# A change to a kernel

A Trainium2 kernel in Tile. Each change is traced through the code before it is run; then its result is given, and at the end why.

## The inputs

From the reference program:

~~~python
kernel_name = 'mk_adaln_d1_jaxref_r4_6d898b'
~~~

The reference program's inputs, by name, type and shape:

~~~text
L0_attn_x: float32 [2, 2048, 256]
L0_attn_qkv_w: float32 [768, 256]
L0_attn_qkv_b: float32 [768]
L0_attn_proj_w: float32 [256, 256]
L0_attn_proj_b: float32 [256]
L0_ffn_gate_w: float32 [8, 256]
L0_ffn_gate_b: float32 [8]
L0_ffn_expert_bias: float32 [8]
L0_ffn_w1: float32 [8, 256, 1024]
L0_ffn_b1: float32 [8, 1024]
L0_ffn_w2: float32 [8, 1024, 256]
L0_ffn_b2: float32 [8, 256]
L0_c: float32 [2, 256]
L0_wmod: float32 [256, 1536]
~~~

## The kernel

This version passes the check below.

~~~python
from contextlib import ExitStack
import numpy as np
import concourse.bass as bass
import concourse.tile as tile
from concourse import mybir
from concourse.bass import ds, ts
from concourse.masks import make_identity
from concourse._compat import with_exitstack
F32 = mybir.dt.float32
F32R = mybir.dt.float32r
I32 = mybir.dt.int32
AF = mybir.ActivationFunctionType
ALU = mybir.AluOpType
AX = mybir.AxisListType
NOSYNC = mybir.DependencyInfo(mybir.DependencyClass.NoSync, mybir.DependencyReason.DATA)
PSUM = bass.MemoryType.PSUM
DRAM = bass.MemoryType.DRAM
P = 128
B, N, C = 2, 2048, 256
H, D = 16, 16
NC2 = C // P
QB = 512
NQB = N // QB
TB = QB // P
NKT = N // P
NG = 4
KD = D + 1
KS = 3 * D
E, FF = 8, 1024
NF = FF // P
NTOK = B * N
NTT = NTOK // P
NEARLY = NTOK - 2 * QB
SOME = NEARLY // P - E + 1
SOME_PAIRS = -(-(SOME - E) // 2)
PAIRS = -(-(NTT - SOME - E) // 2)
SINGLES = NTT + E - 1 - SOME - 2 * PAIRS
W1ROW = NC2 * FF + NF
W2ROW = NF * C + C
NOBODY = 2.0 * NTOK
EPS = 1e-5
SCALE = D**-0.5
LEAD = 20
@with_exitstack
def adaln_block_kernel(ctx: ExitStack, tc: tile.TileContext, d: dict, out: bass.AP):
    nc = tc.nc
    def dram(shape, name):
        return dpool.tile(shape, F32, tag=name, name=name)
    dpool = ctx.enter_context(tc.tile_pool(name="scratch", bufs=1, space=DRAM))
    kd = [dram([H, 2, D // 2, 2, N], f"kd{b}") for b in range(B)]
    qd = [dram([H, 2, D // 2, 2, N], f"qd{b}") for b in range(B)]
    vd = [dram([NG, P, NKT, 4 * KD], f"vd{b}") for b in range(B)]
    hx = [dram([n, 2 * C], f"hx{n}") for n in (NEARLY, NTOK)]
    perm = dram([E * NTOK, 1], "perm")
    const = ctx.enter_context(tc.tile_pool(name="const", bufs=1))
    def ctile(shape, name, dtype=F32, pool=const):
        return pool.tile(shape, dtype, tag=name, name=name)
    cT = ctile([P, NC2, B], "cT")
    nc.sync.dma_start(out=cT, in_=d["cT"])
    ident = ctile([P, P], "ident")
    make_identity(nc, ident)
    mhalf = ctile([P, TB], "mhalf")
    nc.gpsimd.memset(mhalf, -0.5)
    xsrc = d["x"].rearrange("(i t p) c -> i p t c", t=TB, p=P)
    mods = ctile([P, 2, NC2, B], "mods")
    sb_row = [ctile([P, C], f"sb{b}") for b in range(B)]
    cb_row = [ctile([P, C], f"cb{b}") for b in range(B)]
    gapb = [ctile([P, C], f"gapb{b}") for b in range(B)]
    gb0 = ctile([P, C], "gb0")
    gbd = ctile([P, C], "gbd")
    cum = ctile([P, E], "cum")
    nc.gpsimd.memset(cum, 0.0)
    gw = ctile([P, NC2, E], "gw")
    gbias = ctile([P, 2, E], "gbias")
    ebase = ctile([P, E], "ebase")
    tri = ctile([P, P], "tri")
    ones = ctile([P, P], "ones")
    nc.gpsimd.memset(ones, 1.0)
    tokid = ctile([P, NTT], "tokid")
    rev = ctile([P, E], "rev")
    ap_ = ctx.enter_context(tc.tile_pool(name="attn_w", bufs=1))
    wk1 = ctx.enter_context(tc.tile_pool(name="work1", bufs=1))
    wk2 = ctx.enter_context(tc.tile_pool(name="work2", bufs=2))
    wk3 = ctx.enter_context(tc.tile_pool(name="work3", bufs=3))
    wk4 = ctx.enter_context(tc.tile_pool(name="work4", bufs=4))
    ptp = ctx.enter_context(tc.tile_pool(name="pt", bufs=8))
    ps_s = ctx.enter_context(tc.tile_pool(name="ps_s", bufs=3, space=PSUM))
    ps_m = ctx.enter_context(tc.tile_pool(name="ps_m", bufs=3, space=PSUM))
    ps_av = ctx.enter_context(tc.tile_pool(name="ps_av", bufs=1, space=PSUM))
    ps_w = ctx.enter_context(tc.tile_pool(name="ps_w", bufs=1, space=PSUM))
    prep = ExitStack()
    pr1 = prep.enter_context(tc.tile_pool(name="prep1", bufs=1))
    pr2 = prep.enter_context(tc.tile_pool(name="prep2", bufs=2))
    pr4 = prep.enter_context(tc.tile_pool(name="prep4", bufs=4))
    def atile(shape, name, dtype=F32):
        return ap_.tile(shape, dtype, tag=name, name=name)
    start_turn = [0]
    starting = [True]
    def wtile(name, shape=(P, QB)):
        if starting[0]:
            start_turn[0] += 1
            pool, tag = ((ps_w, "w"), (ps_s, "s"), (ps_m, "m"))[start_turn[0] % 3]
        else:
            pool, tag = ps_w, "w"
        return pool.tile(list(shape), F32, tag=tag, name=name)
    av = ps_av.tile([P, QB], F32, tag="av", name="av")
    nc.vector.memset(av, 0.0)
    def ptile(shape, name):
        return pr1.tile(shape, F32, tag=name, name=name)
    wqk = ptile([P, NC2, 4, P], "wqk")
    bqk = ptile([P, 4], "bqk")
    wv = ptile([P, NC2, C], "wv")
    vtmp = ptile([P, NG, TB, 4, KD], "vtmp")
    pwg = [atile([P, NC2, C], f"pwg{b}") for b in range(B)]
    kst = [atile([P, 2, N], f"kst{i}", F32R) for i in range(2)]
    vst = [atile([P, NKT, 4, KD], f"vst{i}") for i in range(2)]
    qst = [atile([P, 2, 2, QB], f"qst{i}", F32R) for i in range(3)]
    nmx = atile([P, P], "nmx")
    for i in range(3):
        if i < 2:
            (nc.gpsimd if i else nc.vector).memset(kst[i].bitcast(F32), 1.0)
        nc.gpsimd.memset(qst[i].bitcast(F32), 0.0)
    nc.gpsimd.memset(vtmp[:, :, :, :, D:KD].rearrange("p g t j o -> p (g t) (j o)"), 1.0)
    nc.gpsimd.memset(nmx, 0.0)
    wcol = wk1.tile([P, NC2, 2 * C], F32, tag="T", name="wcol")
    wsrc = d["wmod"].rearrange("(k p) m -> p k m", p=P)
    nc.scalar.dma_start(out=wcol, in_=wsrc[:, :, 0 : 2 * C])
    xin, css = {}, {}
    def load_x(i, key):
        xin[key] = wk3.tile([P, TB, C], F32, tag="x", name="x")
        nc.sync.dma_start(out=xin[key], in_=xsrc[i])
    def load_cs(blk):
        css[blk] = pr2.tile([P, 2, QB], F32, tag="cs", name="cs")
        nc.sync.dma_start(out=css[blk], in_=d["cs"][:, :, ts(blk, QB)])
    load_x(0, ("x", 0))
    nc.scalar.dma_start(out=wqk, in_=d["wqk"])
    nc.scalar.dma_start(out=bqk, in_=d["bqk"])
    load_cs(0)
    load_x(1, ("x", 1))
    nc.scalar.dma_start(out=wv, in_=d["wv"])
    load_cs(1)
    load_x(2, ("x", 2))
    load_x(3, ("x", 3))
    sc = ctile([P, NC2, B], "sc")
    nc.scalar.activation(sc, cT, AF.Exp, scale=-1.0)
    nc.vector.tensor_scalar_add(sc, sc, 1.0)
    nc.vector.reciprocal(sc, sc)
    nc.vector.tensor_mul(sc, cT, sc)
    pm = wtile("pm", (P, 2, NC2, B))
    for i in range(2):
        for ch in range(NC2):
            for k in range(NC2):
                nc.tensor.matmul(
                    pm[:, i, ch, :], wcol[:, k, ds(i * C + ch * P, P)], sc[:, k, :],
                    start=(k == 0), stop=(k == NC2 - 1),
                )
    nc.vector.tensor_copy(mods[:, 0], pm[:, 0])
    nc.vector.tensor_scalar_add(mods[:, 1], pm[:, 1], 1.0)
    def mod_rows():
        wrow = wk1.tile([P, NC2, 4 * C], F32, tag="dd", name="wrow")
        nc.sync.dma_start(out=wrow, in_=wsrc[:, :, 2 * C :])
        pw = wk1.tile([P, NC2, C], F32, tag="ot", name="pw")
        nc.sync.dma_start(out=pw, in_=d["pw"])
        pb = ptile([P, C], "pb")
        nc.sync.dma_start(out=pb, in_=d["pb"].partition_broadcast(P))
        vbT = ptile([P, NC2], "vbT")
        nc.sync.dma_start(out=vbT, in_=d["vbT"])
        scb = wk1.tile([P, NC2, B, P], F32, tag="T", name="scb")
        nc.gpsimd.tensor_copy(scb, sc.unsqueeze(3).to_broadcast([P, NC2, B, P]))
        vbb = ptile([P, NC2, P], "vbb")
        nc.gpsimd.tensor_copy(vbb, vbT.unsqueeze(2).to_broadcast([P, NC2, P]))
        for dst, name in ((gw, "gw"), (tri, "tri"), (tokid, "tokid")):
            nc.sync.dma_start(out=dst, in_=d[name])
        for dst, name in ((ebase, "ebase"), (rev, "rev")):
            nc.sync.dma_start(out=dst, in_=d[name].partition_broadcast(P))
        nc.sync.dma_start(out=gbias[:, 0, :], in_=d["gate_b"].partition_broadcast(P))
        nc.sync.dma_start(out=gbias[:, 1, :], in_=d["expert_bias"].partition_broadcast(P))
        yield
        for b in range(B):
            for kind in range(4):
                pg = wtile("pg", (P, C))
                for k in range(NC2):
                    nc.tensor.matmul(
                        pg, scb[:, k, b, :], wrow[:, k, ts(kind, C)],
                        start=(k == 0), stop=(k == NC2 - 1),
                    )
                if kind in (0, 3):
                    g = ptile([P, C], "g") if kind == 0 else (gb0, gbd)[b]
                    sgn = ptile([P, C], "sgn")
                    mag = ptile([P, C], "mag")
                    nc.vector.tensor_copy(g, pg)
                    nc.vector.tensor_scalar(sgn, g, 0.0, 2.0, ALU.is_ge, ALU.mult)
                    nc.vector.tensor_scalar_add(sgn, sgn, -1.0)
                    nc.vector.tensor_scalar(mag, g, -1.0, None, ALU.mult)
                    nc.vector.tensor_tensor(mag, mag, g, ALU.max)
                    nc.vector.tensor_scalar(mag, mag, 0.25, None, ALU.max)
                    nc.vector.tensor_mul(g, sgn, mag)
                    if kind == 0:
                        nc.gpsimd.tensor_tensor(
                            pwg[b], pw, g.unsqueeze(1).to_broadcast([P, NC2, C]), ALU.mult
                        )
                        nc.gpsimd.tensor_tensor(gapb[b], pb, g, ALU.mult)
                        yield
                        pv = wtile("pv", (P, C))
                        for k in range(NC2):
                            nc.tensor.matmul(
                                pv, vbb[:, k, :], pwg[b][:, k, :],
                                start=(k == 0), stop=(k == NC2 - 1),
                            )
                        nc.vector.tensor_tensor(gapb[b], gapb[b], pv, ALU.add)
                elif kind == 1:
                    nc.vector.tensor_copy(sb_row[b], pg)
                else:
                    nc.vector.tensor_scalar_add(cb_row[b], pg, 1.0)
                yield
        nc.gpsimd.tensor_tensor(gbd, gbd, gb0, ALU.subtract)
        nobody = ptile([P, E * NTT], "sgn")
        nc.gpsimd.memset(nobody, NOBODY)
        nc.sync.dma_start(out=perm.rearrange("(p r) o -> p (r o)", p=P), in_=nobody)
    scattered = {}
    def scatter(key, **args):
        one = nc.gpsimd.indirect_dma_start(**args).ins
        for other in scattered.setdefault(key, []):
            tc.declare_no_dep(one, other, reason="different rows")
        scattered[key].append(one)
    def stats(src):
        st = wk2.tile([P, TB, 6], F32, tag="st", name="st")
        mv = wk2.tile([P, TB, 2], F32, tag="mv", name="mv")
        rstd = wk2.tile([P, TB], F32, tag="rstd", name="rstd")
        shift = wk2.tile([P, TB], F32, tag="shift", name="shift")
        for t in range(TB):
            nc.vector.bn_stats(st[:, t, :], src(t))
            nc.vector.bn_aggr(mv[:, t, :], st[:, t, :])
            yield
        nc.gpsimd.tensor_scalar(rstd, mv[:, :, 1], EPS, None, ALU.add)
        nc.gpsimd.tensor_tensor(rstd, rstd, mhalf, ALU.pow)
        nc.vector.scalar_tensor_tensor(
            shift, mv[:, :, 0], -1.0, rstd, ALU.mult, ALU.mult
        )
        yield
        return shift, rstd
    def hat(eng, dst, src, shift, rstd, t):
        if eng is nc.scalar:
            eng.activation(
                dst, src, AF.Identity, bias=shift[:, t : t + 1], scale=rstd[:, t : t + 1]
            )
        else:
            eng.tensor_scalar(
                dst, src, rstd[:, t : t + 1], shift[:, t : t + 1], ALU.mult, ALU.add
            )
    def layernorm1(b, key, h, engines):
        x = xin.pop(key)
        shift, rstd = yield from stats(lambda t: x[:, t, :])
        for t in range(TB):
            hat(engines[t], x[:, t, :], x[:, t, :], shift, rstd, t)
            if t % 2:
                yield
        yield
        for ch in range(NC2):
            p = wtile("ln_t")
            for t in range(TB):
                nc.tensor.transpose(p[:, ts(t, P)], x[:, t, ts(ch, P)], ident)
            nc.scalar.activation(
                h[:, ch, :], p, AF.Identity,
                bias=mods[:, 0, ch, b : b + 1], scale=mods[:, 1, ch, b : b + 1],
            )
            yield
    def rope(h, kind, blk, dst):
        cs = css[blk]
        parts = []
        for eo in range(2):
            p = wtile("qk")
            for k in range(NC2):
                nc.tensor.matmul(
                    p, wqk[:, k, 2 * kind + eo, :], h[:, k, :],
                    start=(k == 0), stop=(k == NC2 - 1),
                )
            t = pr2.tile([P, 2, QB], F32, tag=f"t{eo}", name="t")
            for trig in range(2):
                nc.vector.scalar_tensor_tensor(
                    t[:, trig, :], p, bqk[:, 2 * kind + eo : 2 * kind + eo + 1], cs[:, trig, :],
                    ALU.add, ALU.mult,
                )
            parts.append(t)
            yield
        r, o = parts
        nc.gpsimd.tensor_tensor(r[:, 0, :], r[:, 0, :], o[:, 1, :], ALU.subtract)
        nc.gpsimd.tensor_tensor(r[:, 1, :], r[:, 1, :], o[:, 0, :], ALU.add)
        yield
        hi = pr2.tile([P, 2, QB], F32R, tag="hi", name="hi")
        nc.scalar.copy(hi, r)
        yield
        nc.gpsimd.tensor_tensor(r, r, hi.bitcast(F32), ALU.subtract)
        for l, part in enumerate((hi.bitcast(F32), r)):
            nc.sync.dma_start(out=dst[:, l, :, :, ts(blk, QB)], in_=part)
            yield
    def values(b, h, blk):
        for half in range(2):
            p = wtile("v", (P, 2, C))
            for t in range(2):
                for k in range(NC2):
                    nc.tensor.matmul(
                        p[:, t, :], h[:, k, ts(2 * half + t, P)], wv[:, k, :],
                        start=(k == 0), stop=(k == NC2 - 1),
                    )
            for t in range(2):
                nc.scalar.copy(
                    vtmp[:, :, 2 * half + t, :, 0:D],
                    p[:, t, :].rearrange("p (g j d) -> p g j d", g=NG, j=4),
                )
            yield
        nc.sync.dma_start(
            out=vd[b][:, :, ts(blk, TB), :].rearrange("g p t c -> p g (t c)"),
            in_=vtmp.rearrange("p g t j d -> p g (t j d)"),
        )
        yield
    def load_k(b, g, cols=slice(0, N)):
        k = kst[(b * NG + g) % 2]
        for j in range(2):
            s = kd[b].rearrange("h l d e n -> h l (d e) n")[4 * g + j : 4 * g + 4 : 2, :, :, cols]
            for i, l in enumerate((0, 0, 1)):
                (nc.scalar if starting[0] and j else nc.sync).dma_start(
                    out=k[ds(64 * j + D * i, D), :, cols].bitcast(F32),
                    in_=s[:, l].rearrange("p e n -> e p n"),
                )
    def load_v(b, g):
        nc.sync.dma_start(
            out=vst[(b * NG + g) % 2].rearrange("p t j d -> p t (j d)"), in_=vd[b][g]
        )
    def load_q(u):
        b, g, qb = units[u]
        for j in range(2):
            s = qd[b].rearrange("h l d e n -> h l (d e) n")[
                4 * g + j : 4 * g + 4 : 2, :, :, ts(qb, QB)
            ]
            for i, l in enumerate((0, 1, 0)):
                (nc.scalar if starting[0] and j else nc.sync).dma_start(
                    out=qst[u % 3][ds(64 * j + D * i, D), j].bitcast(F32),
                    in_=s[:, l].rearrange("p e n -> e p n"),
                )
    units = [(b, g, qb) for b in range(B) for g in range(NG) for qb in range(NQB)]
    NU = len(units)
    mxs = {}
    before = []
    def queue(one):
        if before:
            tc.add_manual_dep(one.ins, before[0].name, NOSYNC, reason="order")
        before[:] = [one.ins]
    HEADS = [(0, 0), (0, 1), (1, 0), (1, 1)]
    def max_mm(u, s, c):
        q, k = qst[u % 3], kst[u // NQB % 2]
        kc, qt = s // 4, s % 4
        p, j = HEADS[c]
        pm = ps_m.tile([P, QB], F32, tag="m", name="pm")
        one = nc.tensor.matmul(
            pm, q[0 : P - 1, j, p, ts(qt, P)], k[0 : P - 1, p, ts(kc, QB)],
            start=True, stop=True,
        )
        queue(one)
        nc.vector.tensor_reduce(mxs[u][:, 2 * j + p, qt, kc : kc + 1], pm, AX.X, ALU.max)
    def gather_max(u):
        nc.vector.tensor_reduce(
            nmx[:, 0:16].unsqueeze(2), mxs.pop(u).rearrange("p c t k -> p (c t) k"),
            AX.X, ALU.max, negate=True,
        )
    def set_shift(u):
        p = wtile("mt", (P, P))
        nc.tensor.transpose(p, nmx, ident)
        nt = wk2.tile([16, P], F32R, tag="nt", name="nt")
        nc.vector.tensor_copy(nt, p[0:16, :])
        nc.sync.dma_start(
            out=qst[u % 3][P - 1 : P]
            .bitcast(F32)
            .rearrange("o j p (t n) -> o (j p t) n", n=P),
            in_=nt.bitcast(F32),
        )
    def score(u, i, c):
        q, k = qst[u % 3], kst[u // NQB % 2]
        p, j = HEADS[c]
        s = ps_s.tile([P, QB], F32, tag="s", name="s")
        one = nc.tensor.matmul(
            s, k[:, p, ts(i, P)], q[:, j, p, :], start=True, stop=True
        )
        queue(one)
        pt = ptp.tile([P, QB], F32, tag="pt", name="pt")
        nc.scalar.activation(pt, s, AF.Exp, scale=SCALE)
        return pt
    def weigh(u, i, pts):
        v = vst[u // NQB % 2]
        for c in (1, 2, 3, 0):
            one = nc.tensor.matmul(
                av[ds(c * 32, KD), :], v[:, i, c, :], pts[c],
                start=(i == 0), stop=(i == NKT - 1),
            )
            queue(one)
    atts = {}
    def normalize(u, ot):
        b, g, qb = units[u]
        if g == 0:
            atts[b, qb] = wk4.tile([P, TB, C], F32, tag="att", name="att")
        yield
        p = wtile("ot_t", (P, TB, P))
        for t in range(TB):
            nc.tensor.transpose(p[:, t, :], ot[:, ts(t, P)], ident)
        pv = p.rearrange("p t (j r) -> p t j r", j=4)
        rec = wk2.tile([P, TB, 4], F32, tag="rec", name="rec")
        nc.vector.reciprocal(rec, pv[:, :, :, D])
        nc.vector.tensor_tensor(
            atts[b, qb][:, :, ts(g, 4 * D)].rearrange("p t (j d) -> p t j d", j=4),
            pv[:, :, :, 0:D],
            rec.unsqueeze(3).to_broadcast([P, TB, 4, D]),
            ALU.mult,
        )
        yield
    def transposed(src, copy):
        T = wk1.tile([P, NC2, QB], F32, tag="T", name="T")
        for ch in range(NC2):
            p = wtile("T_t")
            for t in range(TB):
                nc.tensor.transpose(p[:, ts(t, P)], src(t)[:, ts(ch, P)], ident)
            copy(T[:, ch, :], p)
            yield
        return T
    def finish_block(b, qb, fast):
        i = b * NQB + qb
        small = nc.vector if fast else nc.gpsimd
        load_x(i, ("r", i))
        yield
        xg = xin.pop(("r", i))
        gp = gapb[b].unsqueeze(1).to_broadcast([P, TB, C])
        small.tensor_tensor(xg, xg, gp, ALU.add)
        att = atts.pop((b, qb))
        aT = yield from transposed(lambda t: att[:, t, :], nc.scalar.copy)
        dd = wk1.tile([P, TB, 2 * C], F32, tag="dd", name="dd")
        for half in range(2):
            p = wtile("po", (P, 2, C))
            for t in range(2):
                for k in range(NC2):
                    nc.tensor.matmul(
                        p[:, t, :], aT[:, k, ts(2 * half + t, P)], pwg[b][:, k, :],
                        start=(k == 0), stop=(k == NC2 - 1),
                    )
            nc.vector.tensor_tensor(
                dd[:, ts(half, 2), C:], p, xg[:, ts(half, 2), :], ALU.add
            )
            yield
        shift, rstd = yield from stats(lambda t: dd[:, t, C:])
        h2 = dd[:, :, 0:C]
        for t in range(TB):
            hat(small, h2[:, t, :], dd[:, t, C:], shift, rstd, t)
            if t % 2:
                yield
        small.tensor_tensor(h2, h2, cb_row[b].unsqueeze(1).to_broadcast([P, TB, C]), ALU.mult)
        yield
        small.tensor_tensor(h2, h2, sb_row[b].unsqueeze(1).to_broadcast([P, TB, C]), ALU.add)
        yield
        yield
        for rows in hx:
            if (i + 1) * QB <= rows.shape[0]:
                nc.sync.dma_start(
                    out=rows[ts(i, QB), :].rearrange("(t p) c -> p t c", p=P), in_=dd
                )
        hT = yield from transposed(lambda t: h2[:, t, :], nc.scalar.copy)
        shape = [P, TB, E]
        p = wtile("gate", shape)
        for t in range(TB):
            for k in range(NC2):
                nc.tensor.matmul(
                    p[:, t, :], hT[:, k, ts(t, P)], gw[:, k, :],
                    start=(k == 0), stop=(k == NC2 - 1),
                )
        lg = wk2.tile(shape, F32, tag="lg", name="lg")
        mask = wk2.tile(shape, F32, tag="mask", name="mask")
        best = wk2.tile([P, TB], F32, tag="best", name="best")
        bb = best.unsqueeze(2).to_broadcast(shape)
        for k in range(2):
            nc.vector.tensor_tensor(
                lg, lg if k else p, gbias[:, k, :].unsqueeze(1).to_broadcast(shape), ALU.add
            )
        nc.vector.tensor_reduce(best, lg, AX.X, ALU.max)
        nc.vector.tensor_tensor(lg, lg, bb, ALU.is_equal)
        nc.vector.tensor_tensor(lg, lg, rev.unsqueeze(1).to_broadcast(shape), ALU.mult)
        nc.vector.tensor_reduce(best, lg, AX.X, ALU.max)
        nc.vector.tensor_tensor(mask, lg, bb, ALU.is_equal)
        cm = wk2.tile(shape, F32, tag="cm", name="cm")
        small.tensor_copy(cm[:, 0, :], cum)
        for t in range(TB):
            small.tensor_tensor(
                cm[:, t + 1, :] if t + 1 < TB else cum, cm[:, t, :], mask[:, t, :], ALU.add
            )
        yield
        p = wtile("rank", shape)
        nc.tensor.matmul(
            p.rearrange("p t e -> p (t e)"), tri, mask.rearrange("p t e -> p (t e)"),
            start=True, stop=False,
        )
        nc.tensor.matmul(
            p.rearrange("p t e -> p (t e)"), ones, cm.rearrange("p t e -> p (t e)"),
            start=False, stop=True,
        )
        nc.vector.tensor_tensor(lg, p, ebase.unsqueeze(1).to_broadcast(shape), ALU.add)
        nc.vector.tensor_tensor(lg, lg, mask, ALU.mult)
        nc.vector.tensor_reduce(best, lg, AX.X, ALU.add)
        row = wk2.tile([P, TB], I32, tag="row", name="row")
        nc.vector.tensor_copy(row, best)
        yield
        for t in range(TB):
            scatter(
                "perm", out=perm[:, :],
                out_offset=bass.IndirectOffsetOnAxis(ap=row[:, t : t + 1], axis=0),
                in_=tokid[:, i * TB + t : i * TB + t + 1], in_offset=None,
            )
        yield
    moe = {}
    def open_moe():
        prep.close()
        for name, bufs in (("m1", 1), ("m2", 2), ("m3", 3), ("m5", 5)):
            moe[name] = ctx.enter_context(tc.tile_pool(name=name, bufs=bufs))
        for name, n in (("some", NTT), ("all", NTT), ("odd", NTT // 2), ("slot", NTT), ("enum", E)):
            moe[name] = mtile([P, n], name)
            nc.sync.dma_start(out=moe[name], in_=d[name].partition_broadcast(P))
        moe["upto"] = mtile([P, E, E], "upto")
        nc.sync.dma_start(out=moe["upto"], in_=d["upto"].partition_broadcast(P).rearrange("p (e f) -> p e f", e=E))
        moe["part"] = mtile([P, 1], "part")
        nc.sync.dma_start(out=moe["part"], in_=d["part"])
    def mtile(shape, name, dtype=F32):
        return moe["m1"].tile(shape, dtype, tag=name, name=name)
    def tables(pairs, singles, lim, rows):
        ng, ns = pairs + singles, 2 * pairs + singles
        tt, red = nc.vector.tensor_tensor, nc.vector.tensor_reduce
        enum = moe["enum"]
        def summed(shape, vec, by, op, name):
            big = mtile(shape, "big")
            tt(big, vec, by, op)
            r = mtile(shape[:2], name)
            red(r, big, AX.X, ALU.add)
            return r
        def over(vec, n):
            return vec.unsqueeze(2).to_broadcast([P, vec.shape[1], n])
        def under(vec, n):
            return vec.unsqueeze(1).to_broadcast([P, n, vec.shape[1]])
        p = wtile("cnt", (P, E))
        nc.tensor.matmul(p, ones, cum, start=True, stop=True)
        cnt = mtile([P, E], "cnt")
        nc.vector.tensor_copy(cnt, p)
        left = summed([P, E, NTT], over(cnt, NTT), under(moe[lim], E), ALU.is_gt, "left")
        taken = moe.get("taken")
        if taken is None:
            taken = moe["taken"] = mtile([P, E], "taken")
            nc.vector.memset(taken, 0.0)
        else:
            tt(left, left, taken, ALU.subtract)
        yield
        row, te = mtile([P, ns], "lrow"), mtile([P, ng], "te")
        iw = mtile([P, ng], f"iw{lim}", I32)
        for g, n, at, gat in ((2, pairs, 0, 0), (1, singles, 2 * pairs, pairs)):
            number = left
            if g == 2:
                number = summed(
                    [P, E, NTT // 2], over(left, NTT // 2), under(moe["odd"], E), ALU.is_gt, "half"
                )
            end = summed([P, E, E], under(number, E), moe["upto"], ALU.mult, "end")
            base, where = mtile([P, E], "base"), mtile([P, E], "where")
            tt(base, end, number, ALU.subtract)
            nc.vector.scalar_tensor_tensor(where, enum, float(NTT), taken, ALU.mult, ALU.add)
            nc.vector.scalar_tensor_tensor(where, base, -float(g), where, ALU.mult, ALU.add)
            slot = moe["slot"][:, 0:n]
            shape = [P, n, E]
            oh, ge = mtile(shape, "oh"), mtile(shape, "ge")
            tt(oh, over(slot, E), under(base, n), ALU.is_ge)
            tt(ge, over(slot, E), under(end, n), ALU.is_ge)
            tt(oh, oh, ge, ALU.subtract)
            s_where = summed(shape, oh, under(where, n), ALU.mult, "s_where")
            tiles = row[:, at : at + g * n].rearrange("p (n g) -> p n g", g=g)
            for h in range(g):
                nc.vector.scalar_tensor_tensor(
                    tiles[:, :, h], slot, float(g), s_where, ALU.mult, ALU.add
                )
                if h:
                    nc.vector.tensor_scalar(tiles[:, :, h], tiles[:, :, h], float(h), None, ALU.add)
            s_te = summed(shape, oh, under(enum, n), ALU.mult, "s_te")
            nc.vector.tensor_scalar(
                iw[:, gat : gat + n], s_te, float(P), moe["part"], ALU.mult, ALU.add
            )
            if g == 2 or lim == "some":
                for bound in (end, base):
                    nc.vector.tensor_scalar(bound, bound, float(n), None, ALU.min)
                tt(base, end, base, ALU.subtract)
                nc.vector.scalar_tensor_tensor(taken, base, float(g), taken, ALU.mult, ALU.add)
                nc.vector.scalar_tensor_tensor(left, base, -float(g), left, ALU.mult, ALU.add)
            yield
        tt(row, row, ident[:, 0:ns], ALU.mult)
        rowp = mtile([P, 1], "rowp")
        red(rowp, row, AX.X, ALU.add)
        irow = mtile([P, 1], "irow", I32)
        nc.vector.tensor_copy(irow, rowp)
        who = mtile([P, P], "who")
        read = nc.gpsimd.indirect_dma_start(
            out=who, out_offset=None, in_=perm.rearrange("(r p) o -> r (p o)", p=P),
            in_offset=bass.IndirectOffsetOnAxis(ap=irow, axis=0),
        ).ins
        p = wtile("who_p", (P, P))
        nc.tensor.transpose(p, who, ident)
        tok = mtile([P, ns], "tok")
        nc.vector.tensor_copy(tok, p[:, 0:ns])
        if lim == "all":
            empty = mtile([P, singles], "empty")
            red(empty, oh, AX.X, ALU.add)
            nc.vector.tensor_scalar(empty, empty, -NOBODY, NOBODY, ALU.mult, ALU.add)
            tt(tok[:, 2 * pairs :], tok[:, 2 * pairs :], empty, ALU.add)
        iin = mtile([P, ns], f"iin{lim}", I32)
        nc.vector.tensor_scalar(iin, tok, float(NTOK - 1), None, ALU.min)
        iout = mtile([P, ns], f"iout{lim}", I32)
        nc.vector.tensor_copy(iout, tok)
        in_b1 = mtile([P, ns], f"in_b1{lim}")
        nc.vector.tensor_scalar(in_b1, tok, float(N), None, ALU.is_ge)
        yield
        for i in range(ng):
            cols = range(2 * i, 2 * i + 2) if i < pairs else range(pairs + i, pairs + i + 1)
            groups.append((iw[:, i : i + 1], cols, iin, iout, in_b1, rows, read))
    outd = out.rearrange("b n c -> (b n) c")
    groups = []
    w1s, w2s, xs, xTs, hids = {}, {}, {}, {}, {}
    def fetch(s):
        iw, cols, iin, _, _, rows, read = groups[s]
        xs[s] = []
        for i in cols:
            xs[s].append(moe["m5"].tile([P, 2 * C], F32, tag="xr", name="xr"))
            last = nc.gpsimd.indirect_dma_start(
                out=xs[s][-1], out_offset=None, in_=rows[:, :],
                in_offset=bass.IndirectOffsetOnAxis(ap=iin[:, i : i + 1], axis=0),
            ).ins
        for ws, name, width, other in ((w1s, "ew1", W1ROW, read), (w2s, "ew2", W2ROW, last)):
            ws[s] = moe["m2"].tile([P, width], F32, tag=name, name=name)
            with tc.issue_after(last if s else other):
                nc.gpsimd.indirect_dma_start(
                    out=ws[s], out_offset=None, in_=d[name],
                    in_offset=bass.IndirectOffsetOnAxis(ap=iw, axis=0),
                )
    def turn(s):
        g = len(xs[s])
        p = ps_w.tile([P, NC2, g, P], F32, tag="w", name="xT_p")
        for h in range(g):
            for k in range(NC2):
                nc.tensor.transpose(p[:, k, h, :], xs[s][h][:, ts(k, P)], ident)
        xTs[s] = moe["m2"].tile([P, NC2, g * P], F32, tag="xT", name="xT")
        nc.vector.tensor_copy(xTs[s], p.rearrange("p k g n -> p k (g n)"))
    def up(s):
        g, w, xT = len(xs[s]), w1s.pop(s), xTs.pop(s)
        hids[s] = [
            moe["m3"].tile([P, NF // 2, g * P], F32, tag="hid", name="hid") for _ in range(2)
        ]
        per = QB // (g * P)
        for f0 in range(0, NF, per):
            p = ps_m.tile([P, per, g * P], F32, tag="m", name="ph")
            for i in range(per):
                for k in range(NC2):
                    nc.tensor.matmul(
                        p[:, i, :], w[:, ds(k * FF + (f0 + i) * P, P)], xT[:, k, :],
                        start=(k == 0), stop=(k == NC2 - 1),
                    )
            for i in range(per):
                f = f0 + i
                hid = hids[s][f // 4][:, f % 4, :]
                bias = w[:, NC2 * FF + f : NC2 * FF + f + 1]
                if f0 // per % 2:
                    nc.vector.tensor_scalar(hid, p[:, i, :], bias, 0.0, ALU.add, ALU.max)
                else:
                    nc.scalar.activation(hid, p[:, i, :], AF.Relu, bias=bias)
    def down(s):
        _, cols, _, iout, in_b1, _, _ = groups[s]
        w, hid = w2s.pop(s), hids.pop(s)
        for h, (i, xr) in enumerate(zip(cols, xs.pop(s))):
            p = ps_s.tile([P, C], F32, tag="s", name="py")
            for f in range(NF):
                nc.tensor.matmul(
                    p, hid[f // 4][:, f % 4, ts(h, P)], w[:, ts(f, C)],
                    start=(f == 0), stop=(f == NF - 1),
                )
            gb = moe["m1"].tile([P, C], F32, tag="gb", name="gb")
            nc.vector.scalar_tensor_tensor(
                gb, gbd, in_b1[:, i : i + 1], gb0, ALU.mult, ALU.add
            )
            y = moe["m2"].tile([P, C], F32, tag="yo", name="yo")
            nc.vector.tensor_tensor(y, p, w[:, ds(NF * C, C)], ALU.add)
            nc.vector.tensor_tensor(y, y, gb, ALU.mult)
            nc.vector.tensor_tensor(y, y, xr[:, C:], ALU.add)
            scatter(
                "out", out=outd,
                out_offset=bass.IndirectOffsetOnAxis(ap=iout[:, i : i + 1], axis=0),
                in_=y, in_offset=None, bounds_check=NTOK - 1, oob_is_err=False,
            )
    def experts():
        fetch(0)
        fetch(1)
        yield
        turn(0)
        yield
        up(0)
        s = 0
        while s < len(groups):
            yield
            if s + 1 < len(groups):
                turn(s + 1)
            if s + 2 < len(groups):
                fetch(s + 2)
            yield
            if s + 1 < len(groups):
                up(s + 1)
            yield
            down(s)
            s += 1
    def run(gen):
        for _ in gen:
            pass
    def skewed(gens, by):
        live, turn = [], 0
        gens = list(gens)
        while gens or live:
            if gens and turn % by == 0:
                live.append(gens.pop(0))
            turn += 1
            live = [g for g in live if next(g, run) is not run]
    h0 = [pr4.tile([P, NC2, QB], F32, tag="h", name="h0") for _ in range(NQB)]
    def first(blk):
        yield from layernorm1(0, ("x", blk), h0[blk], (nc.scalar,) * TB)
        yield from rope(h0[blk], 1, blk, kd[0])
        if blk == 0:
            yield from rope(h0[0], 0, 0, qd[0])
            load_q(0)
        if blk + 2 < NQB:
            load_cs(blk + 2)
        load_k(0, 0, slice(blk * QB, (blk + 1) * QB))
    skewed([first(blk) for blk in range(NQB)], 6)
    for blk in range(NQB):
        run(values(0, h0[blk], blk))
    load_v(0, 0)
    load_cs(1)
    run(rope(h0[1], 0, 1, qd[0]))
    load_q(1)
    def rest_of_first():
        for blk in range(2, NQB):
            load_cs(blk)
            yield
            yield from rope(h0[blk], 0, blk, qd[0])
            if blk == 2:
                load_q(blk)
        yield from mod_rows()
    def second(blk):
        i = NQB + blk
        load_x(i, ("x", i))
        load_cs(blk)
        yield
        yield
        h = pr4.tile([P, NC2, QB], F32, tag="h", name="h")
        yield from layernorm1(1, ("x", i), h, (nc.gpsimd,) * TB)
        yield from rope(h, 1, blk, kd[1])
        yield from rope(h, 0, blk, qd[1])
        yield from values(1, h, blk)
    todo = [rest_of_first()] + [second(blk) for blk in range(NQB)]
    urgent, later = [], []
    def advance(queue, k=1):
        while queue and k:
            if next(queue[0], run) is run:
                queue.pop(0)
            else:
                k -= 1
    def first_experts():
        yield from tables(SOME_PAIRS, SOME - 2 * SOME_PAIRS, "some", hx[0])
        later.append(experts())
        advance(later)
    starting[0] = False
    last = None
    for T in range(-LEAD, NU * NKT):
        u, i = divmod(T, NKT)
        mu, ms = divmod(T + LEAD, NKT)
        if mu < NU and ms == 0:
            mxs[mu] = wk2.tile([P, 4, TB, 4], F32, tag="mx", name="mx")
        if T >= 0 and i == 1:
            if 3 <= u + 2 < NU:
                load_q(u + 2)
            if u % NQB == 0 and u + NQB < NU:
                load_k(*units[u + NQB][:2])
        if T >= 0 and i == 2 and u % NQB == 0 and u + NQB < NU:
            load_v(*units[u + NQB][:2])
        if ms == 0 and 0 < mu <= NU:
            set_shift(mu - 1)
        pts = []
        for c in range(4):
            if T >= 0:
                pts.append(score(u, i, c))
            if mu < NU:
                max_mm(mu, ms, c)
        if mu < NU and ms == NKT - 1:
            gather_max(mu)
        if last is not None:
            weigh(*last)
            lu, li, _ = last
            if li == NKT - 1:
                ot = wk1.tile([P, QB], F32, tag="ot", name="ot")
                nc.scalar.copy(ot, av)
                urgent.append(normalize(lu, ot))
                b, g, qb = units[lu]
                if g == NG - 1:
                    urgent.append(finish_block(b, qb, u == NU - 1))
                    if (b * NQB + qb + 1) * QB == NEARLY:
                        urgent.append(first_experts())
        last = (u, i, pts) if T >= 0 else None
        advance(urgent, 2)
        advance(todo)
        if not todo and not moe:
            open_moe()
    weigh(*last)
    ot = wk1.tile([P, QB], F32, tag="ot", name="ot")
    nc.scalar.copy(ot, av)
    urgent.append(normalize(NU - 1, ot))
    urgent.append(finish_block(B - 1, NQB - 1, True))
    urgent.append(tables(PAIRS, SINGLES, "all", hx[1]))
    while urgent:
        advance(urgent, 2)
        advance(later)
    while later:
        advance(later)
def _rope_tables():
    pos = np.arange(N, dtype=np.float32)
    inv = np.float32(1.0) / np.float32(10000.0) ** (
        np.arange(0, D, 2, dtype=np.float32) / np.float32(D)
    )
    freqs = (pos[None, :] * inv.astype(np.float32)[:, None]).astype(np.float32)
    cs = np.stack([np.cos(freqs), np.sin(freqs)], axis=1)
    return np.tile(cs, (H, 1, 1))
def kernel(**inputs):
    import concourse.bacc as _bacc
    import concourse.tile as _tile
    from concourse.bass_utils import run_bass_kernel_spmd as _run
    a = {k.removeprefix("L0_"): np.asarray(v) for k, v in inputs.items()}
    wqk, bqk = [], []
    for i in range(2):
        w = a["attn_qkv_w"][i * C : (i + 1) * C].reshape(H, D, C)
        bias = a["attn_qkv_b"][i * C : (i + 1) * C].reshape(H, D)
        for eo in range(2):
            wqk.append(w[:, eo::2].reshape(P, C))
            bqk.append(bias[:, eo::2].reshape(P))
    wqk = np.stack(wqk).transpose(2, 0, 1).reshape(NC2, P, 4, P).transpose(1, 0, 2, 3)
    def chunked(w):
        return w.reshape(NC2, P, -1).transpose(1, 0, 2)
    ew1 = np.concatenate(
        [
            a["ffn_w1"].reshape(E, NC2, P, FF).transpose(0, 2, 1, 3).reshape(E, P, NC2 * FF),
            a["ffn_b1"].reshape(E, NF, P).transpose(0, 2, 1),
        ],
        axis=2,
    ).reshape(E * P, W1ROW)
    ew2 = np.concatenate(
        [
            a["ffn_w2"].reshape(E, NF, P, C).transpose(0, 2, 1, 3).reshape(E, P, NF * C),
            np.broadcast_to(a["ffn_b2"][:, None, :], (E, P, C)),
        ],
        axis=2,
    ).reshape(E * P, W2ROW)
    f32 = np.float32
    arrays = {
        "x": a["attn_x"].reshape(NTOK, C),
        "wqk": wqk,
        "bqk": np.stack(bqk, axis=1),
        "wv": chunked(a["attn_qkv_w"][2 * C :].T),
        "vbT": a["attn_qkv_b"][2 * C :].reshape(NC2, P).T,
        "pw": chunked(a["attn_proj_w"].T),
        "pb": a["attn_proj_b"],
        "cs": _rope_tables(),
        "cT": a["c"].T.reshape(NC2, P, B).transpose(1, 0, 2),
        "wmod": a["wmod"],
        "gw": chunked(a["ffn_gate_w"].T),
        "gate_b": a["ffn_gate_b"],
        "expert_bias": a["ffn_expert_bias"],
        "ew1": ew1,
        "ew2": ew2,
        "tri": np.triu(np.ones((P, P), f32), 1),
        "tokid": np.arange(NTOK, dtype=f32).reshape(NTT, P).T,
        "ebase": np.arange(E, dtype=f32) * NTOK,
        "rev": E - np.arange(E, dtype=f32),
        "enum": np.arange(E, dtype=f32),
        "slot": np.arange(NTT, dtype=f32),
        "all": np.arange(NTT, dtype=f32) * P,
        "some": np.arange(NTT, dtype=f32) * P + P - 1,
        "odd": np.arange(NTT // 2, dtype=f32) * 2 + 1,
        "upto": np.tril(np.ones((E, E), f32)).reshape(E * E),
        "part": np.arange(P, dtype=f32).reshape(P, 1),
    }
    nc = _bacc.Bacc("TRN2", target_bir_lowering=False, num_devices=1)
    sent, d = {}, {}
    for name, v in arrays.items():
        sent[f"in_{name}"] = v = np.ascontiguousarray(v)
        d[name] = nc.dram_tensor(
            f"in_{name}", v.shape, mybir.dt.from_np(v.dtype), kind="ExternalInput"
        ).ap()
    out = nc.dram_tensor("out_x", (B, N, C), F32, kind="ExternalOutput").ap()
    with _tile.TileContext(nc, schedule_with_timeline_sim=True) as tc:
        adaln_block_kernel(tc, d, out)
    r = _run(nc, [sent], core_ids=[0])
    return r.results[0]["out_x"]
~~~

## The check

Each version is built for the chip and then run in the instruction-level simulator with its race detector on. The run must end, and the outputs must be finite and agree with the reference within bounds. A version can fail by a data race, a semaphore race, a deadlock, NaN or inf, wrong values, a read of memory that it has not written, or a refusal by the build. The simulator fills memory that was never written with NaN and refuses most reads of bytes that still belong to an earlier tile. Tile gives a tile its slot at its first write; tiles of one tag take their slots in the order in which the code first writes them, while other ready work may be reordered; a deadlock over slots is found when the kernel is built.

## Change 1, to the kernel above

~~~diff
--- before.py
+++ after.py
@@ -91,7 +91,6 @@
     prep = ExitStack()
     pr1 = prep.enter_context(tc.tile_pool(name="prep1", bufs=1))
     pr2 = prep.enter_context(tc.tile_pool(name="prep2", bufs=2))
-    pr4 = prep.enter_context(tc.tile_pool(name="prep4", bufs=4))
     def atile(shape, name, dtype=F32):
         return ap_.tile(shape, dtype, tag=name, name=name)
     start_turn = [0]
@@ -105,11 +104,11 @@
         return pool.tile(list(shape), F32, tag=tag, name=name)
     av = ps_av.tile([P, QB], F32, tag="av", name="av")
     nc.vector.memset(av, 0.0)
-    def ptile(shape, name):
-        return pr1.tile(shape, F32, tag=name, name=name)
-    wqk = ptile([P, NC2, 4, P], "wqk")
+    def ptile(shape, name, dtype=F32):
+        return pr1.tile(shape, dtype, tag=name, name=name)
+    wqk = ptile([P, 2, NC2, 4, P], "wqk", F32R)
     bqk = ptile([P, 4], "bqk")
-    wv = ptile([P, NC2, C], "wv")
+    wv = ptile([P, 2, NC2, C], "wv", F32R)
     vtmp = ptile([P, NG, TB, 4, KD], "vtmp")
     pwg = [atile([P, NC2, C], f"pwg{b}") for b in range(B)]
     kst = [atile([P, 2, N], f"kst{i}", F32R) for i in range(2)]
@@ -133,14 +132,20 @@
         css[blk] = pr2.tile([P, 2, QB], F32, tag="cs", name="cs")
         nc.sync.dma_start(out=css[blk], in_=d["cs"][:, :, ts(blk, QB)])
     load_x(0, ("x", 0))
-    nc.scalar.dma_start(out=wqk, in_=d["wqk"])
+    wqk32 = pr2.tile([P, NC2, 4, P], F32, tag="t0", name="wqk32")
+    nc.scalar.dma_start(out=wqk32, in_=d["wqk"])
     nc.scalar.dma_start(out=bqk, in_=d["bqk"])
     load_cs(0)
     load_x(1, ("x", 1))
-    nc.scalar.dma_start(out=wv, in_=d["wv"])
+    wv32 = pr2.tile([P, NC2, C], F32, tag="t1", name="wv32")
+    nc.scalar.dma_start(out=wv32, in_=d["wv"])
     load_cs(1)
     load_x(2, ("x", 2))
-    load_x(3, ("x", 3))
+    def split(dst, src, eng):
+        nc.scalar.copy(dst[:, 0], src)
+        eng.tensor_tensor(dst[:, 1], src, dst[:, 0].bitcast(F32), ALU.subtract)
+    split(wqk, wqk32, nc.vector)
+    split(wv, wv32, nc.vector)
     sc = ctile([P, NC2, B], "sc")
     nc.scalar.activation(sc, cT, AF.Exp, scale=-1.0)
     nc.vector.tensor_scalar_add(sc, sc, 1.0)
@@ -161,13 +166,14 @@
         nc.sync.dma_start(out=wrow, in_=wsrc[:, :, 2 * C :])
         pw = wk1.tile([P, NC2, C], F32, tag="ot", name="pw")
         nc.sync.dma_start(out=pw, in_=d["pw"])
-        pb = ptile([P, C], "pb")
+        tmp = pr2.tile([P, 6, C], F32, tag="h", name="tmp")
+        pb = tmp[:, 3, :]
         nc.sync.dma_start(out=pb, in_=d["pb"].partition_broadcast(P))
         vbT = ptile([P, NC2], "vbT")
         nc.sync.dma_start(out=vbT, in_=d["vbT"])
         scb = wk1.tile([P, NC2, B, P], F32, tag="T", name="scb")
         nc.gpsimd.tensor_copy(scb, sc.unsqueeze(3).to_broadcast([P, NC2, B, P]))
-        vbb = ptile([P, NC2, P], "vbb")
+        vbb = tmp[:, 4, :].rearrange("p (k n) -> p k n", k=NC2)
         nc.gpsimd.tensor_copy(vbb, vbT.unsqueeze(2).to_broadcast([P, NC2, P]))
         for dst, name in ((gw, "gw"), (tri, "tri"), (tokid, "tokid")):
             nc.sync.dma_start(out=dst, in_=d[name])
@@ -185,9 +191,9 @@
                         start=(k == 0), stop=(k == NC2 - 1),
                     )
                 if kind in (0, 3):
-                    g = ptile([P, C], "g") if kind == 0 else (gb0, gbd)[b]
-                    sgn = ptile([P, C], "sgn")
-                    mag = ptile([P, C], "mag")
+                    g = tmp[:, 0, :] if kind == 0 else (gb0, gbd)[b]
+                    sgn = tmp[:, 1, :]
+                    mag = tmp[:, 2, :]
                     nc.vector.tensor_copy(g, pg)
                     nc.vector.tensor_scalar(sgn, g, 0.0, 2.0, ALU.is_ge, ALU.mult)
                     nc.vector.tensor_scalar_add(sgn, sgn, -1.0)
@@ -214,7 +220,7 @@
                     nc.vector.tensor_scalar_add(cb_row[b], pg, 1.0)
                 yield
         nc.gpsimd.tensor_tensor(gbd, gbd, gb0, ALU.subtract)
-        nobody = ptile([P, E * NTT], "sgn")
+        nobody = tmp[:, 5, :]
         nc.gpsimd.memset(nobody, NOBODY)
         nc.sync.dma_start(out=perm.rearrange("(p r) o -> p (r o)", p=P), in_=nobody)
     scattered = {}
@@ -256,24 +262,28 @@
             if t % 2:
                 yield
         yield
+        h32 = pr2.tile([P, NC2, QB], F32, tag="t0", name="h32")
         for ch in range(NC2):
             p = wtile("ln_t")
             for t in range(TB):
                 nc.tensor.transpose(p[:, ts(t, P)], x[:, t, ts(ch, P)], ident)
             nc.scalar.activation(
-                h[:, ch, :], p, AF.Identity,
+                h32[:, ch, :], p, AF.Identity,
                 bias=mods[:, 0, ch, b : b + 1], scale=mods[:, 1, ch, b : b + 1],
             )
             yield
+        split(h, h32, engines[0] if b else nc.vector)
+        yield
+    PRODUCTS = [(l, m, k) for l, m in ((0, 0), (1, 0), (0, 1)) for k in range(NC2)]
     def rope(h, kind, blk, dst):
         cs = css[blk]
         parts = []
         for eo in range(2):
             p = wtile("qk")
-            for k in range(NC2):
+            for n, (l, m, k) in enumerate(PRODUCTS):
                 nc.tensor.matmul(
-                    p, wqk[:, k, 2 * kind + eo, :], h[:, k, :],
-                    start=(k == 0), stop=(k == NC2 - 1),
+                    p, wqk[:, l, k, 2 * kind + eo, :], h[:, m, k, :],
+                    start=(n == 0), stop=(n == len(PRODUCTS) - 1),
                 )
             t = pr2.tile([P, 2, QB], F32, tag=f"t{eo}", name="t")
             for trig in range(2):
@@ -298,10 +308,10 @@
         for half in range(2):
             p = wtile("v", (P, 2, C))
             for t in range(2):
-                for k in range(NC2):
+                for n, (l, m, k) in enumerate(PRODUCTS):
                     nc.tensor.matmul(
-                        p[:, t, :], h[:, k, ts(2 * half + t, P)], wv[:, k, :],
-                        start=(k == 0), stop=(k == NC2 - 1),
+                        p[:, t, :], h[:, m, k, ts(2 * half + t, P)], wv[:, l, k, :],
+                        start=(n == 0), stop=(n == len(PRODUCTS) - 1),
                     )
             for t in range(2):
                 nc.scalar.copy(
@@ -721,26 +731,26 @@
                 live.append(gens.pop(0))
             turn += 1
             live = [g for g in live if next(g, run) is not run]
-    h0 = [pr4.tile([P, NC2, QB], F32, tag="h", name="h0") for _ in range(NQB)]
+    h0 = {}
+    def split_h():
+        return pr2.tile([P, 2, NC2, QB], F32R, tag="h", name="h")
     def first(blk):
+        h0[blk] = split_h()
         yield from layernorm1(0, ("x", blk), h0[blk], (nc.scalar,) * TB)
+        if blk == 0:
+            load_x(3, ("x", 3))
         yield from rope(h0[blk], 1, blk, kd[0])
-        if blk == 0:
-            yield from rope(h0[0], 0, 0, qd[0])
-            load_q(0)
+        load_k(0, 0, slice(blk * QB, (blk + 1) * QB))
+        if blk < 2:
+            yield from rope(h0[blk], 0, blk, qd[0])
+            load_q(blk)
         if blk + 2 < NQB:
             load_cs(blk + 2)
-        load_k(0, 0, slice(blk * QB, (blk + 1) * QB))
-    skewed([first(blk) for blk in range(NQB)], 6)
-    for blk in range(NQB):
-        run(values(0, h0[blk], blk))
+        yield from values(0, h0[blk], blk)
+    skewed([first(blk) for blk in range(NQB)], 8)
     load_v(0, 0)
-    load_cs(1)
-    run(rope(h0[1], 0, 1, qd[0]))
-    load_q(1)
     def rest_of_first():
         for blk in range(2, NQB):
-            load_cs(blk)
             yield
             yield from rope(h0[blk], 0, blk, qd[0])
             if blk == 2:
@@ -752,7 +762,7 @@
         load_cs(blk)
         yield
         yield
-        h = pr4.tile([P, NC2, QB], F32, tag="h", name="h")
+        h = split_h()
         yield from layernorm1(1, ("x", i), h, (nc.gpsimd,) * TB)
         yield from rope(h, 1, blk, kd[1])
         yield from rope(h, 0, blk, qd[1])
~~~

### Trace

1. Hunks in order.
- `pr4` goes, and with it tag "h" in four slots of 4 KiB.
- `ptile` takes a dtype. `wqk` becomes [P,2,NC2,4,P] F32R and `wv` [P,2,NC2,C] F32R.
- Staging tiles `wqk32` (tag "t0") and `wv32` ("t1") arrive; `split` writes high and low planes; the early `load_x(3)` is gone.
- `mod_rows`: `pb`, `vbb`, `g`, `sgn`, `mag`, `nobody` become rows of `tmp`, tag "h" of `pr2`.
- `layernorm1`: `h32` in tag "t0", then `split(h, h32, ...)`.
- `rope` and `values`: six F32R products per group instead of two F32 ones.
- `first`: q, v and loads reordered, skew 8; `rest_of_first` drops `load_cs`; `second` uses `split_h()`.

2. Space, in bytes per partition, small tiles rounded up to 32.
- const 10208. attn_w: pwg 4096 + kst 32768 + vst 8704 + qst 24576 + nmx 512 = 70656.
- work1: 4096 + 8192 + 2048 = 14336. work2: 1472 x 2 = 2944. work3 12288, work4 16384, pt 16384. Subtotal 143200.
- prep1 now: 8192 + 32 + 4096 + 4352 + 32 = 16704. prep2: (cs 4096 + t0 4096 + t1 4096 + hi 4096 + h 8192) x 2 = 49152.
- Total 209056. The Trainium skill's SBUF page gives about 208 KiB usable, so about 3,700 remain. The growth is about 1 KiB, and the MoE pools opened after `prep.close()` are unchanged. The sum fits.

3. Shapes in shared tags. `wqk32` is 2·4·128·4 = 4096 bytes and `h32` 2·512·4 = 4096, both equal to the "t0" slot. `wv32` is 2048 in a 4096 slot. `tmp` is 6·256·4 = 6144 in an 8192 slot. `nobody = tmp[:, 5, :]` is 256 wide, and E*NTT = 8·32 = 256. `vbb` rearranges 256 columns to [2,128]. All agree.

4. Turn table for `skewed(..., 8)`. In `first`, `stats` yields 5 times, the hats 2, one plain yield, the two transposes 2, the split 1. So h32 is first written in segment 9 and h in segment 11. Rope k is segments 12 to 17. For blk 0 and 1, rope q is 18 to 23 and values 24 to 26. For blk 2 and 3, values are 18 to 20. Block b runs segment n at turn 8b + n - 1, and earlier blocks go first in a turn.

5. Tag "h", two slots: can h0[2] want a slot while h0[0] still has reads later in the code? h0[2] is first written at turn 16+10 = 26. The last reads of h0[0] are the `values` matmuls at segments 24 and 25, turns 23 and 24. h0[3] is written at turn 34; h0[1] is last read at turn 32. No inversion. h0[2] and h0[3] then stay live for `rest_of_first`, which reads exactly those two.

6. Tag "t0", two slots, in first-write order: wqk32; H0 at turn 8, K0 11, H1 16, Q0 17, K1 19, H2 24, Q1 25, K2 27, H3 32, K3 35. A rope tile ends with its second DMA in its sixth segment; an h32 ends at its split.
- H1 (16): K0 is live, H0 ended at 10.
- Q0 (17): K0's last DMA is traced at turn 16.
- K1 (19): H1 ended at 18, Q0 lasts to 22.
- H2 (24): K1 ends at turn 24, block 1 ahead of block 2.
- Q1 (25): only H2 is live. K2 (27): H2 ended at 26.
- H3 (32): K2's last DMA is at 32, block 2 ahead of block 3, and Q1 ended at 30. K3 (35): H3 ended at 34.
At no point does a third tile need a slot whose releaser is later in the code. Tag "t1" has only ropes after wv32 and is looser, and "hi" likewise.

7. Is `vtmp`, a single buffer, overwritten by block 2 before block 1's DMA takes it? Block 1 writes at turns 31 and 32 and traces its DMA at segment 26, turn 33. Block 2 writes half 0 at segment 18, also turn 33, after block 1 in the `live` list. The DMA's read precedes the overwrite in the code, so Tile orders the write behind it. Tight, but correct. Block 0's DMA is turn 25; blocks 2 and 3 are at 35 and 43.

8. `css`, two slots. `load_cs(2)` comes at turn 23; css[0] was last read by rope q at turn 18. `load_cs(3)` comes at turn 31; css[1] was last read at 26. Block 2 needs css[2] at 27. With `load_cs` removed from `rest_of_first`, do css[2] and css[3] still hold their tables? The next cs tile is `load_cs(0)` in `second(0)`, and `advance` finishes `rest_of_first` first. They do.

9. `x`, three slots: `load_x(3)` is traced at turn 11, after block 0's transposes at turns 8 and 9, so x[0] is free. Its key exists before block 3 begins at turn 24.

10. `load_k` for a block follows that block's rope k DMAs (segments 16 and 17), and `load_q(blk)` follows rope q for blk 0 and 1. `load_q(2)` is still in `rest_of_first`. `load_v(0, 0)` follows all four values. DRAM tiles are tracked, so each load waits for its writes.

11. `tmp` against `second`: it is written after rope q of blocks 2 and 3, so the slot of h0[2] comes free. `second(0)` takes the other slot, and `second(1)` follows all of `mod_rows`. Each row is written before it is read: pb by DMA, vbb by GpSimd, g, sgn and mag by VectorE, nobody by memset. The reuse for b = 1 is in code order and tracked.

12. Arithmetic. `PRODUCTS` is (0,0), (1,0), (0,1) over k = 0, 1: w_hi·h_hi, w_lo·h_hi, w_hi·h_lo. `start` is at n = 0 and `stop` at n = 5, so the first matmul clears the bank's bits, as the Trainium skill's PSUM page requires. In `values`, group t = 0 finishes before t = 1 starts in the same bank; clearing drops bits, not data. Only the lo·lo term is lost, the same scheme the score matmuls use. Values should stay near fp32.

13. Operand legality. Both matmul operands are F32R, as in `score`. `nc.scalar.copy` to F32R matches `hi`, and VectorE writing F32R matches `nt`. A GpSimd `tensor_tensor` writing F32R in `second` (`engines[0] if b`) is new: SBUF operands only, with F32 inputs through `bitcast`. The Trainium skill does not say that GpSimd refuses this dtype, nor that it accepts it; this stays a small residual risk of a build refusal.

14. Weighing. Slots, tables, staging and PSUM groups all close in code order, and space fits by about 3.7 KB. The riskiest access is the reuse of "h" by h0[2], closed by `yield from values(0, h0[blk], blk)` running two turns earlier. The residual is the F32R output on GpSimd. Forecast: the version should pass.

Verdict before the run: it passes the check (chance of passing: 85 in 100).

### Result

The version passed the check.

## Why change 1 passed

A near version deadlocked:

~~~text
DeadlockException: Deadlock detected!
Tile x_4536 (needed by I-4537, InstDMACopy from kernel.py::130) is waiting for a slot of tag 'x' (without tag= or offset=, a tile's tag is its name) of pool 'work3' (bufs=3); all of that tag's slots are held by x_1250, x_2349, x_3431.
Tile cs_3433 (needed by I-3434, InstDMACopy from kernel.py::133) is waiting for a slot of tag 'cs' (without tag= or offset=, a tile's tag is its name) of pool 'prep2' (bufs=2); all of that tag's slots are held by cs_1252, cs_2351.
Tile ot_t_1641 (needed by I-1642, InstMatmult from kernel.py::418) is waiting for a slot of tag 'w' of pool 'ps_w' (bufs=1); all of that tag's slots are held by ln_t_1601.
[cut]
~~~

From that version to this one:

~~~diff
--- before.py
+++ after.py
@@ -263,18 +263,14 @@
                 yield
         yield
-        turned = []
+        h32 = pr2.tile([P, NC2, QB], F32, tag="t0", name="h32")
         for ch in range(NC2):
             p = wtile("ln_t")
             for t in range(TB):
                 nc.tensor.transpose(p[:, ts(t, P)], x[:, t, ts(ch, P)], ident)
-            turned.append(p)
-            yield
-        h32 = x.rearrange("p t c -> p (t c)").rearrange("p (k n) -> p k n", k=NC2)
-        for ch, p in enumerate(turned):
             nc.scalar.activation(
                 h32[:, ch, :], p, AF.Identity,
                 bias=mods[:, 0, ch, b : b + 1], scale=mods[:, 1, ch, b : b + 1],
             )
-        yield
+            yield
         split(h, h32, engines[0] if b else nc.vector)
         yield
~~~

The place where the near version broke was `p = wtile("ln_t")` in `layernorm1`. Once `starting[0] = False`, every `wtile` comes from `ps_w`, tag "w", with `bufs=1`. In this version each chunk takes the slot, is transposed and is drained into `h32[:, ch, :]` by the activation before its `yield`. No other "w" tile is traced in between, and `h32` is a separate "t0" tile, so the drain waits for no later transpose.

The near version yielded after the first transposes and drained both chunks later, into a view of `x`. Between its yields the main loop runs `advance(urgent, 2)`, where `normalize` can take `ot_t`. The message shows that: `ot_t_1641` waits for "w", held by `ln_t_1601`. That is chunk 0, since a chunk 1 holding the slot could be drained without waiting for any later tile. That chunk's drain is traced after the second chunk's transposes and overwrites `x`, which they still read. The second `ln_t` needs the same single slot and stands behind `ot_t` in the tag's order, which closes the cycle. It would close without `ot_t` too, because chunk 0 holds the only slot until its drain. The waits for `x` and `cs` are likely downstream: `second` cannot advance.

The rule that puts the second `ln_t` behind `ot_t`, that tiles of one tag are first written in code order, comes from the check's text. During startup `wtile` rotates over three pools, so the same split there had more room (not run separately).

The trace in hindsight. The slot sums recount: 209056 of about 212,800 bytes, and the "h" and "t0" turns agree. Steps 5 and 6 decided the forecast, for startup only. The single "w" slot after `starting[0] = False`, the place where the near version broke, was not walked; step 14's claim that slots close rests on less than it covers. The pass settles step 13's doubt for build and simulator: GpSimd writing F32R is accepted. It settles nothing about the chip.

To carry over. When a change moves the reader of a PSUM tile across a `yield`, check which tiles, of its own generator or of others, take the same single-slot tag in between, and whether the reader's destination makes it wait for a later tile of that tag.
